# A change to a kernel

A Trainium2 kernel in raw Bass. Each change is traced through the code before it is run; then its result is given, and at the end why.

## The inputs

The reference program's inputs, by name, type and shape:

~~~text
L0_attn_data: float32 [8, 256, 512]
L0_attn_mask: int32 [512, 512]
L0_attn_weight: float32 [512, 512]
L0_attn_bias: float32 [512]
L0_ffn_router_weight: float32 [64, 512]
L0_ffn_router_bias: float32 [64]
L0_ffn_expert_bias: float32 [64, 512]
L1_attn_Wq: float32 [4096, 512]
L1_attn_Wk_down: float32 [256, 512]
L1_attn_Wv_down: float32 [256, 512]
L1_attn_Wk_up: float32 [1024, 256]
L1_attn_Wv_up: float32 [1024, 256]
L1_attn_Wo: float32 [512, 4096]
L1_ffn_gate_w: float32 [1376, 512]
L1_ffn_up_w: float32 [1376, 512]
L1_ffn_down_w: float32 [512, 1376]
L1_ffn_gate_scale: float32 []
L1_ffn_up_scale: float32 []
L1_ffn_down_scale: float32 []
~~~

## The kernel

This version passes the check below. Parts that the changes do not touch are left out, as marked.

~~~python
from contextlib import ExitStack
import concourse.bass as bass
from concourse import mybir
F32 = mybir.dt.float32
F32R = mybir.dt.float32r
I32 = mybir.dt.int32
ALU = mybir.AluOpType
ACT = mybir.ActivationFunctionType
AX_X = mybir.AxisListType.X
P = 128
HID = 512
KC = HID // P
BATCH, SEQ = 8, 256
TOKENS = BATCH * SEQ
TILES = TOKENS // P
EXPERTS = 64
# ... lines 17 to 19 left out
GROUP = 4
# ... lines 21 to 33 left out
def known(t):
    return isinstance(t, int)
def skewed(eng, depth, body, first=None, tail=None):
    if first is None:
        first = depth + depth % 2 + 2
    for i in range(first):
        body(i, i % 2, lambda k, i=i: i - k >= 0)
    with eng.Fori(first // 2, TILES // 2) as j:
        for par in range(2):
            body(2 * j + par, par, lambda k: True)
    for i in range(TILES, TILES + depth):
        body(i, i % 2, lambda k, i=i: i - k < TILES)
        if tail:
            tail(i - TILES)
class LayerNorm:
    def __init__(self, sb, sem, name, half, ready):
# ... lines 50 to 53 left out
        self.factors = sb(f"factors_{name}", [P, TILES, 2])
        self.half = half
        self.ready = ready
# ... lines 57 to 61 left out
    def stats(self, dve, src, t, par):
        dve.bn_stats(self.bn[:, par, :], src).then_inc(self.bn_done, 1)
    def aggregate(self, dve, t, par):
        wait_alone(dve, self.bn_done, t + 1, self.ready)
        dve.bn_aggr(self.mv[:, par, :], self.bn[:, par, :]).then_inc(self.mv_done, 1)
    def variance(self, dve, t, par):
        dve.wait_ge(self.mv_done, t + 1)
        dve.tensor_scalar(self.neg_mean[:, bass.ds(t, 1)], self.mv[:, par, 0:1], -1.0, None, ALU.mult)
        dve.tensor_scalar(self.ve[:, bass.ds(t, 1)], self.mv[:, par, 1:2], EPS, None, ALU.add).then_inc(self.ve_done, 1)
    def power(self, pool, t):
        pool.wait_ge(self.ve_done, t + 1)
        pool.tensor_tensor(self.factor(t, 0), self.ve[:, bass.ds(t, 1)], self.half, ALU.pow).then_inc(self.rstd_done, 1)
        pool.wait_ge(self.rstd_done, t + 1)
        pool.tensor_tensor(self.factor(t, 1), self.neg_mean[:, bass.ds(t, 1)], self.factor(t, 0), ALU.mult).then_inc(self.shift_done, 1)
# ... lines 76 to 80 left out
    def activate(self, act, out, src, t):
        act.wait_ge(self.shift_done, t + 1)
        return act.activation(out, src, ACT.Identity, bias=self.factor(t, 1), scale=self.factor(t, 0))
def wait_alone(eng, done, value, ready):
    if not known(value):
        eng.lower_val(value)
    eng.wait_ge(ready, 1)
    eng.wait_ge(done, value)
def tile_of(x, t):
    return x[:, bass.ds(t, 1), :].rearrange("p a f -> p (a f)")
def hi_part(act, parts, src):
    return act.activation(parts[HI], src, ACT.Copy)
def lo_part(dve, parts, src):
    return dve.tensor_tensor(parts[LO], src, parts[HI].bitcast(F32), ALU.subtract)
def build(nc, x_in, mask_t, w0_t, bias0, router_t, router_bias, expert_bias, kv_weights,
# ... lines 96 to 99 left out
    def sb(name, shape, dt=F32, stack=whole):
        return stack.enter_context(nc.sbuf_tensor(name, shape, dt))
# ... lines 102 to 107 left out
    with whole:
        x = sb("x", [P, TILES, HID])
        ident = sb("ident", [P, P])
        half = sb("half", [P, 1])
        consts = sem("consts")
        ln = [LayerNorm(sb, sem, f"ln{n}", half[:, 0:1], consts) for n in range(4)]
        with ExitStack() as held:
            h3 = split("h3", [P, KC, TOKENS], held)
            with ExitStack() as held_weights:
                kv_w = split("kv_w", [P, TILES, KV_PIECE], held_weights)
                router = RouterWeights(sb, sem, held_weights)
                block_sparse_linear(nc, sem, sb, ps, split, x, ident, half, consts, ln[0], x_in, mask_t, w0_t, bias0,
                                    lambda eng: router.load(eng, router_t, router_bias, expert_bias), kv_weights, kv_w)
                routed_bias_and_keys(nc, sem, sb, ps, split, x, ident, ln[1], ln[2], router, h3, kv_w, k_scr, v_scr)
            attention(nc, sem, sb, ps, split, x, ident, h3, wq_g, wo_g, k_scr, v_scr)
        feed_forward(nc, sem, sb, ps, split, x, ident, ln[3], gate_c, up_c, down_c, scales, out)
def block_sparse_linear(nc, sem, sb, ps, split, x, ident, half, consts, ln, x_in, mask_t, w0_t, bias0, load_next, kv_weights, kv_w):
    with ExitStack() as st:
# ... lines 126 to 133 left out
        ht = [split(f"h0t{n}", [P, KC, P], st) for n in range(2)]
        kv_raw = sb("kv_raw", [P, 2, KV_PIECE], F32, st)
        ps_t = ps("a_ps_t", [P, 2, HID], st)
# ... lines 137 to 144 left out
        h_done, t_done, hi_done, lo_done = sem("a_h_done"), sem("a_t_done"), sem("a_hi_done"), sem("a_lo_done")
        y_done, xb_done, x_done = sem("a_y_done"), sem("a_xb_done"), sem("a_x_done")
        kv_loaded = [sem(f"a_kv_loaded{n}") for n in range(2)]
        kv_hi, kv_lo = sem("a_kv_hi"), sem("a_kv_lo")
        with nc.Block() as block:
            @block.sync
            def _(sp):
                def load(t, par):
                    if not known(t) or t >= 2:
                        sp.wait_ge(x_loaded[par], 8 * (t - par))
                    sp.dma_start(x[:, bass.ds(t, 1), :], x_in[bass.ds(t * P, P), :].rearrange("(a p) f -> p a f", a=1)).then_inc(x_loaded[par], 16)
                def load_kv(t, par):
                    if not known(t) or t >= 2:
                        sp.wait_ge(kv_lo, t - 1)
                    sp.dma_start(kv_raw[:, bass.ds(par, 1), :], kv_weights[bass.ds(t, 1), :, :].rearrange("a p n -> p a n")).then_inc(kv_loaded[par], 16)
                def body(i, par, live):
                    if live(0):
                        load(i, par)
                    if live(4):
                        load_kv(i - 4, par)
                skewed(sp, 4, body)
            @block.scalar
            def _(act):
# ... lines 168 to 173 left out
                def body(i, par, live):
                    if live(2):
                        t, pt = i - 2, par
                        act.wait_ge(t_done, t + 1)
                        if not known(t) or t >= 2:
                            act.wait_ge(y_done, t - 1)
                        hi_part(act, [p[:, :, :] for p in ht[pt]], ps_t[:, pt, :].rearrange("p (c n) -> p c n", c=KC)).then_inc(hi_done, 1)
                    if live(1):
                        t, pt = i - 1, (par - 1) % 2
                        if not known(t) or t >= 2:
                            act.wait_ge(t_done, t - 1)
                        ln.activate(act, h[:, pt, :], tile_of(x, t), t).then_inc(h_done, 1)
                    if live(3):
                        t, pt = i - 3, (par - 3) % 2
                        act.wait_ge(kv_loaded[pt], 8 * (t - pt) + 16)
                        hi_part(act, [tile_of(w, t) for w in kv_w], kv_raw[:, pt, :]).then_inc(kv_hi, 1)
                skewed(act, 3, body)
            @block.gpsimd
            def _(pool):
                pool.memset(half[:, :], -0.5).then_inc(zeroed, 1)
                pool.memset(ident[:, :], 0.0).then_inc(zeroed, 1)
# ... lines 195 to 199 left out
                def body(i, par, live):
                    if live(2):
                        t = i - 2
                        pool.wait_ge(h_done, t + 1)
                        pool.tensor_tensor(tile_of(x, t), tile_of(x, t), bias[:, :], ALU.add).then_inc(xb_done, 1)
                    if live(0):
                        ln.power(pool, i)
                skewed(pool, 2, body)
            @block.vector
            def _(dve):
# ... lines 210 to 215 left out
                dve.tensor_reduce(row_sums[:, :], mask[:, :, :].rearrange("p c (n b) -> p (c n) b", b=BLOCK), AX_X, ALU.add).then_inc(rows_done, 1)
                dve.wait_ge(blocks_done, 1)
                dve.tensor_scalar(block_on[:, :], ps_b[:, 0:KC * HID // BLOCK], 0.0, None, ALU.is_gt).then_inc(on_done, 1)
# ... lines 219 to 221 left out
                dve.tensor_tensor(w_blocks, w_blocks, block_on[:, :].unsqueeze(2).to_broadcast([P, KC * HID // BLOCK, BLOCK]), ALU.mult).then_inc(masked, 1)
                dve.wait_ge(w_hi_done, 1)
                lo_part(dve, [w[:, :, :] for w in w0], w_raw[:, :, :]).then_inc(w_lo_done, 1)
                def body(i, par, live):
                    if live(4):
                        t, pt = i - 4, par
                        dve.wait_ge(y_done, t + 1)
                        dve.wait_ge(xb_done, t + 1)
                        dve.tensor_tensor(tile_of(x, t), ps_y[:, pt, :], tile_of(x, t), ALU.add).then_inc(x_done, 1)
                    if live(0):
                        dve.wait_ge(x_loaded[par], 8 * (i - par) + 16)
                        ln.stats(dve, x[:, bass.ds(i, 1), :], i, par)
                    if live(2):
                        t, pt = i - 2, par
                        dve.wait_ge(hi_done, t + 1)
                        lo_part(dve, [p[:, :, :] for p in ht[pt]], ps_t[:, pt, :].rearrange("p (c n) -> p c n", c=KC)).then_inc(lo_done, 1)
                    if live(0):
                        ln.aggregate(dve, i, par)
                    if live(4):
                        dve.wait_ge(kv_hi, i - 4 + 1)
                        lo_part(dve, [tile_of(w, i - 4) for w in kv_w], kv_raw[:, par, :]).then_inc(kv_lo, 1)
                    if live(0):
                        ln.variance(dve, i, par)
                skewed(dve, 4, body)
            @block.tensor
            def _(pe):
                pe.wait_ge(rows_done, 1)
                pe.wait_ge(const_done, 1)
                pe.matmul(ps_b[:, 0:KC * HID // BLOCK], same_block[:, :], row_sums[:, :], start=True, stop=True).then_inc(blocks_done, 1)
                pe.wait_ge(consts, 1)
                def body(i, par, live):
                    if live(2):
                        t, pt = i - 2, par
                        pe.wait_ge(h_done, t + 1)
                        if not known(t) or t >= 2:
                            pe.wait_ge(lo_done, t - 1)
                        for c in range(KC):
                            last = pe.transpose(ps_t[:, pt, c * P:(c + 1) * P], h[:, pt, c * P:(c + 1) * P], ident[:, :])
                        last.then_inc(t_done, 1)
                    if live(3):
                        t, pt = i - 3, (par - 3) % 2
                        if known(t) and t == 0:
                            pe.wait_ge(w_lo_done, 1)
                        pe.wait_ge(lo_done, t + 1)
                        if not known(t) or t >= 2:
                            pe.wait_ge(x_done, t - 1)
                        for c in range(KC):
                            for n, (a, b) in enumerate(PASSES):
                                last = pe.matmul(ps_y[:, pt, :], ht[pt][a][:, c, :], w0[b][:, c, :],
                                                 start=(c == 0 and n == 0), stop=(c == KC - 1 and n == 2))
                        last.then_inc(y_done, 1)
                skewed(pe, 3, body)
class RouterWeights:
    def __init__(self, sb, sem, stack):
        self.router = sb("router", [P, KC, EXPERTS], F32, stack)
        self.logit_bias = sb("r_bias", [P, EXPERTS], F32, stack)
        self.expert_bias = sb("e_bias", [P, HID], F32, stack)
        self.loaded = sem("b_loaded")
    def load(self, eng, router_t, router_bias, expert_bias):
        eng.dma_start(self.router[:, :, :], router_t.rearrange("(c p) n -> p c n", p=P)).then_inc(self.loaded, 16)
# ... lines 282 to 293 stand in the diff
        self.total = sb("r_total", [P, 2], F32, st)
        self.top = sb("r_top", [P, 2, 8], F32, st)
        self.rest = sb("r_rest", [P, 2, EXPERTS], F32, st)
        self.top_sum = sb("r_top_sum", [P, 2], F32, st)
        self.inv_total = sb("r_inv_total", [P, TILES], F32, st)
        self.weight_sum = sb("r_weight_sum", [P, 2], F32, st)
        self.one_zero = sb("r_one_zero", [P, 2], F32, st)
        self.combined = sb("r_combined", [P, 2, 2], F32, st)
        self.chosen = sb("r_chosen", [P, 2, P], F32, st)
        self.chosen_t = sb("r_chosen_t", [P, 2, P], F32, st)
        self.ps_t, self.ps_l, self.ps_m, self.ps_n = [bank[:, n, :] for n in range(4)]
        self.ps_c = self.ps_t
        for name in ("zeroed", "h_done", "t_done", "ht_done", "l_done", "lb_done", "max_done", "exp_done", "top_done",
                     "rest_done", "inv_done", "chosen_done", "sum_done", "combined_done", "scaled_done", "ct_done",
                     "ctc_done", "mix_done", "x_done", "h_next_done", "tn_done", "hi_done", "lo_done"):
            self.__dict__[name] = sem("b_" + name)
    def transposed(self):
        return self.ps_n.rearrange("p (c n) -> p c n", c=KC)
    def set_constants(self, pool):
        for n, (part, value) in enumerate(((self.one_zero[:, 0:1], 1.0), (self.one_zero[:, 1:2], 0.0),
                                           (self.weights.expert_bias[EXPERTS:P, :], 0.0), (self.chosen[:, :, EXPERTS:P], 0.0))):
            if n:
                pool.wait_ge(self.zeroed, n)
            pool.memset(part, value).then_inc(self.zeroed, 1)
    def await_constants(self, eng):
# ... lines 319 to 329 stand in the diff
            if not known(t) or t >= 2:
                act.wait_ge(self.chosen_done, t - 1)
# ... lines 332 to 338 stand in the diff
            act.wait_ge(self.ct_done, t + 1)
# ... lines 340 to 452 stand in the diff
            if not known(i) or i - 5 >= 0:
                pe.wait_ge(self.ctc_done, i - 5 + 1)
# ... lines 455 to 462 stand in the diff
        down = [("Z", quad, j, 0) for j in range(8)]
        flip = [("C", quad, jp, hg) for jp in range(4) for hg in range(2)]
        keys = [("K", quad, pair, g) for pair in range(2) for g in range(KV_HEADS)]
        values = [("V", quad, tile, part) for tile in range(8) for part in range(2)]
        tasks += down[0:4] + flip[0:2] + down[4:6] + flip[2:4] + down[6:8] + flip[4:6] + keys[0:2] + flip[6:8] + keys[2:] + values
    return tasks
def routed_bias_and_keys(nc, sem, sb, ps, split, x, ident, ln, ln_next, weights, h3, kv_w, k_scr, v_scr):
    SPAN = 4 * SEQ
    BANKS, STAGES = 4, 4
    DEPTH = RoutedBias.DEPTH
    tasks = kv_tasks()
    at = {task: n for n, task in enumerate(tasks)}
    hi_order = [n for n, task in enumerate(tasks) if task[0] != "Z"]
    lo_count = {n: k + 1 for k, n in enumerate(hi_order)}
    down_order = [n for n, task in enumerate(tasks) if task[0] == "Z"]
    down_count = {n: k + 1 for k, n in enumerate(down_order)}
    stage_order = [n for n, task in enumerate(tasks) if task[0] in "KV"]
    stage_count = {n: k for k, n in enumerate(stage_order)}
    with ExitStack() as st:
        whole_w = [w[:, :, :].rearrange("p a n -> p (a n)") for w in kv_w]
        down_w = [w[:, 0:KV_DOWN].rearrange("p (c n) -> p c n", c=KC) for w in whole_w]
        up_w = [[w[:, KV_DOWN + n * KV_UP:KV_DOWN + (n + 1) * KV_UP].rearrange("p (c n) -> p c n", c=2) for w in whole_w] for n in range(2)]
        z = sb("kv_z", [P, 2, KV_HEADS, 2, 2 * LATENT], F32, st)
        latent = split("latent", [P, 4, 4, KV_HEADS, BLOCK], st)
        bank = ps("kv_banks", [P, BANKS, HID], st)
        routed_bank = ps("b_banks", [P, 4, HID], st)
        with ExitStack() as shared:
            routed = RoutedBias(sem, sb, routed_bank, x, ident, ln, ln_next, weights, h3, shared)
        stage = [split(f"kv_stage{n}", [P, HID], st) for n in range(STAGES)]
        task_done, z_done, hi_done, lo_done = sem("kv_task_done"), sem("kv_z_done"), sem("kv_hi_done"), sem("kv_lo_done")
        stored = [sem(f"kv_stored{n}") for n in range(STAGES)]
        def freed(eng, n):
            before = n - BANKS
            if before >= 0:
                if before in down_count:
                    eng.wait_ge(z_done, down_count[before])
                else:
                    eng.wait_ge(lo_done, lo_count[before])
        def outlet(n):
            kind, quad, a, b = tasks[n]
            src = bank[:, n % BANKS, :]
            if kind == "C":
                return ([p[:, a, :, 4 * b:4 * b + 4, :].rearrange("p b h m -> p h b m") for p in latent],
# ... lines 506 to 513 stand in the diff
            def _(pool):
                routed.set_constants(pool)
                skewed(pool, DEPTH, lambda i, par, live: routed.pool_body(pool, i, par, live), first=DEPTH + DEPTH % 2)
            @block.sync
            def _(sp):
                for k, n in enumerate(stage_order):
                    kind, quad, a, b = tasks[n]
                    sp.wait_ge(lo_done, lo_count[n])
                    if k >= STAGES:
                        sp.wait_ge(stored[k % STAGES], 32 * (k // STAGES))
                    for part in (HI, LO):
                        src = stage[k % STAGES][part][:, :].bitcast(F32)
                        if kind == "K":
                            pair = 2 * quad + a
                            sp.dma_start(k_scr[b, part, :, pair * PAIR:(pair + 1) * PAIR], src).then_inc(stored[k % STAGES], 16)
                        else:
                            pair = 2 * quad + a // 4
                            sp.dma_start(v_scr[4 * b:4 * b + 4, pair, part, :, a % 4, :].rearrange("g p d -> p g d"),
                                         src.rearrange("p (g d) -> p g d", g=4)).then_inc(stored[k % STAGES], 16)
                for k in range(STAGES):
                    sp.wait_ge(stored[k], 32 * (len(stage_order) // STAGES))
            @block.scalar
            def _(act):
                def task(n):
                    kind, quad, a, b = tasks[n]
                    act.wait_ge(task_done, n + 1)
                    if kind == "Z":
                        before = [at[("C", q, jp, 1)] for q, jp in [(quad, a // 2 - 2) if a >= 4 else (quad - 1, a // 2 + 2)] if q >= 0]
                        if before:
                            act.wait_ge(task_done, before[0] + 1)
                        act.activation(z[:, a // 2 % 2, :, a % 2, :].rearrange("p h (t l) -> p h t l", t=2),
                                       bank[:, n % BANKS, :].rearrange("p (t h l) -> p h t l", t=2, h=KV_HEADS), ACT.Copy).then_inc(z_done, 1)
                    else:
                        if kind == "C" and quad == 1:
                            act.wait_ge(task_done, at[("K", 0, 1, KV_HEADS - 1) if a < 2 else ("V", 0, 7, 1)] + 1)
                        k = stage_count.get(n, 0)
                        if k >= STAGES:
                            act.wait_ge(stored[k % STAGES], 32 * (k // STAGES))
                        elif n in stage_count:
                            act.wait_ge(routed.lo_done, TILES)
                        parts, src = outlet(n)
                        hi_part(act, parts, src).then_inc(hi_done, 1)
                interleaved(act, routed.act_body, task)
            @block.vector
            def _(dve):
                routed.await_constants(dve)
                def task(n):
                    if n in lo_count:
                        dve.wait_ge(hi_done, lo_count[n])
                        parts, src = outlet(n)
                        lo_part(dve, parts, src).then_inc(lo_done, 1)
                interleaved(dve, routed.dve_body, task)
            @block.tensor
            def _(pe):
                routed.await_constants(pe)
                def task(n):
                    kind, quad, a, b = tasks[n]
                    freed(pe, n)
                    out = bank[:, n % BANKS, :]
                    if kind == "Z":
                        pe.wait_ge(routed.lo_done, (quad + 1) * TILES // 2)
                        for c in range(KC):
                            for m, (u, v) in enumerate(PASSES):
                                tokens = h3[u][:, c, quad * SPAN:(quad + 1) * SPAN].rearrange("p (n j) -> p n j", j=8)[:, :, a]
                                last = pe.matmul(out, tokens, down_w[v][:, c, :], start=(c == 0 and m == 0), stop=(c == KC - 1 and m == 2))
                    elif kind == "C":
                        pe.wait_ge(z_done, down_count[at[("Z", quad, 2 * a + 1, 0)]])
                        for h in range(4):
                            last = pe.transpose(out[:, h * P:(h + 1) * P], z[:, a % 2, 4 * b + h, :, :].rearrange("p j l -> p (j l)"), ident[:, :])
                    elif kind == "K":
                        if (a, b) == (0, 0):
                            pe.wait_ge(lo_done, lo_count[at[("C", quad, 1, 1)]])
                        for c in range(2):
                            for m, (u, v) in enumerate(PASSES):
                                last = pe.matmul(out, up_w[0][u][:, c, b * HEAD:(b + 1) * HEAD],
                                                 latent[v][:, c, 2 * a:2 * a + 2, :, :].rearrange("p b h m -> p (b h m)"),
                                                 start=(c == 0 and m == 0), stop=(c == 1 and m == 2))
                    else:
                        if (a, b) == (0, 0):
                            pe.wait_ge(lo_done, lo_count[at[("C", quad, 3, 1)]])
                        for c in range(2):
                            for m, (u, v) in enumerate(PASSES):
                                rows = latent[u][:, 2 + c, a // 2, 4 * (a % 2):4 * (a % 2) + 4, :].rearrange("p h m -> p (h m)")
                                last = pe.matmul(out, rows, up_w[1][v][:, c, b * HID:(b + 1) * HID],
                                                 start=(c == 0 and m == 0), stop=(c == 1 and m == 2))
                    last.then_inc(task_done, 1)
                interleaved(pe, routed.pe_body, task)
def attention(nc, sem, sb, ps, split, x, ident, h3, wq_g, wo_g, k_scr, v_scr):
    HEADS = 2 * GROUP
    with ExitStack() as st:
# ... lines 604 to 612 left out
        neg_max = sb("neg_max", [P, 2, GROUP, 2], F32, st)
# ... lines 614 to 619 left out
        ps_t = ps_s[:, 2:4, :]
# ... lines 621 to 628 left out
        exped, inv_done, normed = sem("exped"), sem("inv_done"), sem("normed")
        q_done, q_hi, q_read = sem("q_done"), sem("q_hi"), sem("q_read")
        t_done, t_hi, t_lo = sem("pt_done"), sem("pt_hi"), sem("pt_lo")
# ... lines 632 to 640 left out
        with nc.Block() as block:
            @block.sync
            def _(sp):
# ... lines 644 to 647 left out
                def group(g, first, last):
                    for p in range(PAIRS):
# ... lines 650 to 652 left out
                        for part in (HI, LO):
                            sp.dma_start(k[part][:, :, :].rearrange("p b n -> p (b n)").bitcast(F32), k_scr[bass.ds(g, 1), part, :, p * PAIR:(p + 1) * PAIR].rearrange("a p n -> p (a n)")).then_inc(k_loaded, 16)
                        if not (first and p == 0):
                            sp.wait_ge(pv_done, 4 * u)
                        for part in (HI, LO):
                            sp.dma_start(v[part][:, :, :].bitcast(F32), v_scr[bass.ds(g, 1), p, part, :, :, :].rearrange("a p t d -> p (a t) d")).then_inc(v_loaded, 16)
# ... lines 659 to 665 left out
            def _(pool):
# ... lines 667 to 670 left out
                def group(g, first, last):
                    for p in range(PAIRS):
# ... lines 673 to 677 left out
                        pool.tensor_tensor(k_first[:, :, :], parts[HI], parts[LO], ALU.add).then_inc(k_joined, 1)
                        for b in range(2):
                            for h in range(GROUP):
                                wait_alone(pool, inv_done, HEADS * u + GROUP * b + h + 1, mask_done)
                                pool.tensor_scalar(prob[:, b, h, 0:P], prob[:, b, h, 0:P], inv_sum[:, b, h, 0:1], 1.0, ALU.mult, ALU.mult)
                                pool.tensor_scalar(prob[:, b, h, P:3 * P], prob[:, b, h, P:3 * P], inv_sum[:, b, h, 1:2], 1.0,
                                                   ALU.mult, ALU.mult).then_inc(normed, 1)
                groups(pool, group)
            @block.scalar
            def _(act):
# ... lines 688 to 696 left out
                def group(g, first, last):
                    for p in range(PAIRS):
# ... lines 699 to 701 left out
                        def exponentials(b, h):
# ... lines 703 to 705 left out
                            act.activation(prob[:, b, h, P:3 * P], prob[:, b, h, P:3 * P], ACT.Exp, scale=-1.0,
                                           bias=neg_max[:, b, h, 1:2], accum_out=row_sum[:, b, h, 1:2]).then_inc(exped, 1)
# ... lines 708 to 714 left out
                        def prob_hi(b, blk):
                            act.wait_ge(t_done, 6 * u + 3 * b + blk + 1)
                            if not (start and b == 0):
                                act.wait_ge(pv_done, 4 * u + 2 * b - 1 + (blk > 0))
                            hi_part(act, [w[:, blk, :] for w in prob_t], ps_t[:, (b + blk) % 2, :]).then_inc(t_hi, 1)
# ... lines 720 to 758 left out
            def _(dve):
                def query_lo(h, count):
                    dve.wait_ge(q_hi, count)
                    by_tile = ps_q[:, h % 2, :].rearrange("p (b t n) -> p b t n", b=2, t=2)
                    lo_part(dve, [w[:, h, :, :] for w in q_second], by_tile[:, :, 1, :]).then_inc(q_read, 1)
                def add(u, p, b, half):
                    dve.wait_ge(y_done, 4 * u + 2 * b + half + 1)
                    t = 4 * p + 2 * b + half
                    dve.tensor_tensor(x[:, t, :], ps_q[:, half, :], x[:, t, :], ALU.add).then_inc(y_read, 1)
                def weight_lo(w, n, sets):
                    dve.wait_ge(w_hi, 4 * sets + n + 1)
                    lo_part(dve, [part[:, n, :] for part in w], raw[:, n, :]).then_inc(w_lo, 1)
                def group(g, first, last):
                    for p in range(PAIRS):
# ... lines 773 to 775 left out
                        def score(b, h):
                            if not start and h == 0:
                                dve.wait_ge(t_done, 6 * (u - 1) + 3 * b + 3)
# ... lines 779 to 781 left out
                            dve.tensor_tensor_reduce(out=prob[:, b, h, P:3 * P], in0=ps_s[:, h, 2 * P:4 * P], in1=causal[:, :], scale=-SCALE,
                                                     scalar=3.0e38, op0=ALU.add, op1=ALU.min, accum_out=neg_max[:, b, h, 1:2]).then_inc(scored, 1)
                        def inverse(b, h):
                            dve.wait_ge(exped, HEADS * u + GROUP * b + h + 1)
                            dve.reciprocal(inv_sum[:, b, h, :], row_sum[:, b, h, :]).then_inc(inv_done, 1)
# ... lines 787 to 791 left out
                        def prob_lo(b, blk):
                            dve.wait_ge(t_hi, 6 * u + 3 * b + blk + 1)
                            lo_part(dve, [w[:, blk, :] for w in prob_t], ps_t[:, (b + blk) % 2, :]).then_inc(t_lo, 1)
                        def out_lo(b, half):
                            dve.wait_ge(o_hi, 4 * u + 2 * b + half + 1)
                            lo_part(dve, [w[:, half, :, :].rearrange("p h n -> p (h n)") for w in o[b]], ps_o[:, half, :]).then_inc(o_lo, 1)
# ... lines 798 to 839 left out
            def _(pe):
# ... lines 841 to 846 left out
                def group(g, first, last):
                    for p in range(PAIRS):
# ... lines 849 to 876 left out
                        def flip(b, blk):
# ... lines 878 to 886 left out
                            done.then_inc(t_done, 1)
# ... lines 888 to 943 left out
def feed_forward(nc, sem, sb, ps, split, x, ident, ln, gate_c, up_c, down_c, scales, out):
    with ExitStack() as st:
# ... lines 946 to 950 left out
        ht = split("h3t", [P, KC, 4 * P], st)
# ... lines 952 to 959 left out
        h_done, t_done, h_hi, h_lo = sem("f_h_done"), sem("f_t_done"), sem("f_h_hi"), sem("f_h_lo")
        gate_done, up_done, silu_done, prod_done = sem("f_gate_done"), sem("f_up_done"), sem("f_silu_done"), sem("f_prod_done")
        inner_hi, inner_lo = sem("f_inner_hi"), sem("f_inner_lo")
        down_used, y_done, x_done, stored = sem("f_down_used"), sem("f_y_done"), sem("f_x_done"), sem("f_stored")
        LAST = GROUPS - 1
        weights = (gate, up, down)
# ... lines 966 to 975 left out
        with nc.Block() as block:
            @block.sync
            def _(sp):
# ... lines 979 to 984 left out
                def group(g, first, last):
                    for tt in range(4):
                        t = 4 * g + tt
                        sp.wait_ge(x_done, t + 1)
                        sp.dma_start(out[bass.ds(t * P, P), :].rearrange("(a p) f -> p a f", a=1), x[:, bass.ds(t, 1), :]).then_inc(stored, 16)
                groups(sp, group)
                sp.wait_ge(stored, 16 * TILES)
# ... lines 992 to 998 left out
            def _(act):
                def flipped(g):
                    for tt in range(4):
                        act.wait_ge(t_done, 4 * g + tt + 1)
                        ring = tt if known(g) and g == 0 else (FLIP + tt) % 4
                        hi_part(act, [w[:, :, tt * P:(tt + 1) * P] for w in ht], ps_r[:, ring, :].rearrange("p (c n) -> p c n", c=KC)).then_inc(h_hi, 1)
# ... lines 1005 to 1030 left out
            def _(dve):
                def normalize(g, tt):
# ... lines 1033 to 1038 left out
                    if not known(g) or g >= 1:
                        dve.wait_ge(t_done, 4 * (g - 1) + tt + 1)
                    ln.apply(dve, h[:, tt, :], tile, t).then_inc(h_done, 1)
                def flipped(g):
                    for tt in range(4):
                        dve.wait_ge(h_hi, 4 * g + tt + 1)
                        ring = tt if known(g) and g == 0 else (FLIP + tt) % 4
                        lo_part(dve, [w[:, :, tt * P:(tt + 1) * P] for w in ht], ps_r[:, ring, :].rearrange("p (c n) -> p c n", c=KC)).then_inc(h_lo, 1)
                def weight_lo(c):
                    for n, w in enumerate(weights):
                        dve.wait_ge(w_hi, 3 * c + n + 1)
                        lo_part(dve, piece(w, c), raw[n][:, :]).then_inc(w_lo, 1)
                def group(g, first, last):
                    for c in range(CHUNKS):
# ... lines 1053 to 1059 left out
                        dve.scalar_tensor_tensor(act_buf[:, :], ps_r[:, (2 * c + 1) % 4, :], scale[:, 1:2], act_buf[:, :],
                                                 ALU.mult, ALU.mult).then_inc(prod_done, 1)
                        dve.wait_ge(inner_hi, at + 1)
                        lo_part(dve, [w[:, :] for w in inner[c % 2]], act_buf[:, :]).then_inc(inner_lo, 1)
                    if not last:
                        flipped(g + 1)
                    for tt in range(4):
# ... lines 1067 to 1069 left out
                        dve.scalar_tensor_tensor(tile, ps_y[:, tt, :], scale[:, 2:3], tile, ALU.mult, ALU.add).then_inc(x_done, 1)
# ... lines 1071 to 1162 left out
~~~

## The check

Each version is built for the chip and then run in the instruction-level simulator with its race detector on. The run must end, and the outputs must be finite and agree with the reference within bounds. A version can fail by a data race, a semaphore race, a deadlock, NaN or inf, wrong values, a read of memory that it has not written, or a refusal by the build. The simulator fills memory that was never written with NaN and refuses most reads of bytes that still belong to an earlier tile.

## Change 1, to the kernel above

~~~diff
--- before.py
+++ after.py
@@ -282,12 +282,12 @@
         eng.dma_start(self.logit_bias[:, :], router_bias.partition_broadcast(P)).then_inc(self.loaded, 16)
         eng.dma_start(self.expert_bias[0:EXPERTS, :], expert_bias).then_inc(self.loaded, 16)
 class RoutedBias:
-    DEPTH = 9
+    DEPTH = 10
     def __init__(self, sem, sb, bank, x, ident, ln, ln_next, weights, h3, st):
         self.x, self.ident, self.ln, self.ln_next, self.weights, self.h3 = x, ident, ln, ln_next, weights, h3
-        self.h = sb("h1", [P, HID], F32, st)
-        self.ht = sb("h1t", [P, HID], F32, st)
-        self.h_next = sb("h2", [P, HID], F32, st)
+        self.h = sb("h1", [P, 2, HID], F32, st)
+        self.ht = sb("h1t", [P, 2, HID], F32, st)
+        self.h_next = sb("h2", [P, 2, HID], F32, st)
         self.logits = sb("logits", [P, 2, EXPERTS], F32, st)
         self.neg_max = sb("r_neg_max", [P, 2], F32, st)
         self.e = sb("r_exp", [P, 2, EXPERTS], F32, st)
@@ -319,11 +319,12 @@
         eng.wait_ge(self.zeroed, 4)
         eng.wait_ge(self.weights.loaded, 48)
     def pool_body(self, pool, i, par, live):
+        if live(7):
+            self.ln_next.power(pool, i - 7)
         if live(0):
             self.ln.power(pool, i)
-        if live(6):
-            self.ln_next.power(pool, i - 6)
     def act_body(self, act, i, par, live):
+        odd = (par - 1) % 2
         if live(4):
             t, pt = i - 4, par
             act.wait_ge(self.max_done, t + 1)
@@ -332,7 +333,7 @@
             act.activation(self.e[:, pt, :], self.logits[:, pt, :], ACT.Exp, bias=self.neg_max[:, pt:pt + 1],
                            accum_out=self.total[:, pt:pt + 1]).then_inc(self.exp_done, 1)
         if live(5):
-            t, pt = i - 5, (par - 5) % 2
+            t, pt = i - 5, odd
             act.wait_ge(self.combined_done, t + 1)
             act.activation(tile_of(self.x, t), tile_of(self.x, t), ACT.Identity, bias=self.combined[:, pt, 1:2],
                            scale=self.combined[:, pt, 0:1]).then_inc(self.scaled_done, 1)
@@ -340,113 +341,103 @@
             if not known(t) or t >= 2:
                 act.wait_ge(self.mix_done, t - 1)
             act.activation(self.chosen_t[:, pt, :], self.ps_c[:, 0:P], ACT.Copy).then_inc(self.ctc_done, 1)
-        if live(7):
-            t = i - 7
-            if not known(t) or t >= 1:
-                act.wait_ge(self.tn_done, t)
-            self.ln_next.activate(act, self.h_next[:, :], tile_of(self.x, t), t).then_inc(self.h_next_done, 1)
+        if live(8):
+            t, pt = i - 8, par
+            if not known(t) or t >= 2:
+                act.wait_ge(self.tn_done, t - 1)
+            self.ln_next.activate(act, self.h_next[:, pt, :], tile_of(self.x, t), t).then_inc(self.h_next_done, 1)
+        if live(1):
+            t, pt = i - 1, odd
+            if not known(t) or t >= 2:
+                act.wait_ge(self.t_done, t - 1)
+            self.ln.activate(act, self.h[:, pt, :], tile_of(self.x, t), t).then_inc(self.h_done, 1)
         if live(2):
-            t = i - 2
+            t, pt = i - 2, par
             act.wait_ge(self.t_done, t + 1)
-            if not known(t) or t >= 1:
-                act.wait_ge(self.l_done, t)
-            act.activation(self.ht[:, :], self.ps_t, ACT.Copy).then_inc(self.ht_done, 1)
-        if live(1):
-            t = i - 1
-            if not known(t) or t >= 1:
-                act.wait_ge(self.t_done, t)
-            self.ln.activate(act, self.h[:, :], tile_of(self.x, t), t).then_inc(self.h_done, 1)
-        if live(8):
-            t = i - 8
+            if not known(t) or t >= 2:
+                act.wait_ge(self.l_done, t - 1)
+            act.activation(self.ht[:, pt, :], self.ps_t, ACT.Copy).then_inc(self.ht_done, 1)
+        if live(9):
+            t = i - 9
             act.wait_ge(self.tn_done, t + 1)
             hi_part(act, [p[:, :, bass.ds(t * P, P)] for p in self.h3], self.transposed()).then_inc(self.hi_done, 1)
     def dve_body(self, dve, i, par, live):
-        p4, p3, p6 = par, (par - 3) % 2, par
-        t3, t4, t6 = i - 3, i - 4, i - 6
+        odd = (par - 1) % 2
+        t3, t4, t6, t7 = i - 3, i - 4, i - 6, i - 7
+        if live(7):
+            self.ln_next.stats(dve, self.x[:, bass.ds(t7, 1), :], t7, odd)
+        if live(0):
+            self.ln.stats(dve, self.x[:, bass.ds(i, 1), :], i, par)
+        if live(7):
+            self.ln_next.aggregate(dve, t7, odd)
         if live(4):
             wait_alone(dve, self.exp_done, t4 + 1, self.ln.ready)
-            dve.max(self.top[:, p4, :], self.e[:, p4, :]).then_inc(self.top_done, 1)
+            dve.max(self.top[:, par, :], self.e[:, par, :]).then_inc(self.top_done, 1)
         if live(0):
-            self.ln.stats(dve, self.x[:, bass.ds(i, 1), :], i, par)
+            self.ln.aggregate(dve, i, par)
+        if live(7):
+            self.ln_next.variance(dve, t7, odd)
         if live(4):
             wait_alone(dve, self.top_done, t4 + 1, self.ln.ready)
-            dve.match_replace(self.rest[:, p4, :], self.top[:, p4, :], self.e[:, p4, :], 0.0).then_inc(self.rest_done, 1)
+            dve.match_replace(self.rest[:, par, :], self.top[:, par, :], self.e[:, par, :], 0.0).then_inc(self.rest_done, 1)
+        if live(0):
+            self.ln.variance(dve, i, par)
+        if live(4):
+            dve.reduce_sum(self.top_sum[:, par:par + 1], self.top[:, par, :], AX_X)
+            dve.reciprocal(self.inv_total[:, bass.ds(t4, 1)], self.total[:, par:par + 1]).then_inc(self.inv_done, 1)
+            dve.wait_ge(self.rest_done, t4 + 1)
+            if not known(t4) or t4 >= 2:
+                dve.wait_ge(self.ct_done, t4 - 1)
+            dve.tensor_tensor(self.chosen[:, par, 0:EXPERTS], self.e[:, par, :], self.rest[:, par, :], ALU.subtract).then_inc(self.chosen_done, 1)
+            dve.wait_ge(self.inv_done, t4 + 1)
+            dve.tensor_tensor(self.weight_sum[:, par:par + 1], self.top_sum[:, par:par + 1], self.inv_total[:, bass.ds(t4, 1)], ALU.mult).then_inc(self.sum_done, 1)
         if live(6):
             dve.wait_ge(self.mix_done, t6 + 1)
             dve.wait_ge(self.scaled_done, t6 + 1)
             dve.scalar_tensor_tensor(tile_of(self.x, t6), self.ps_m, self.inv_total[:, bass.ds(t6, 1)], tile_of(self.x, t6),
                                      ALU.mult, ALU.add).then_inc(self.x_done, 1)
         if live(4):
-            dve.reduce_sum(self.top_sum[:, p4:p4 + 1], self.top[:, p4, :], AX_X)
-            dve.reciprocal(self.inv_total[:, bass.ds(t4, 1)], self.total[:, p4:p4 + 1]).then_inc(self.inv_done, 1)
-            dve.wait_ge(self.rest_done, t4 + 1)
-            if not known(t4) or t4 >= 2:
-                dve.wait_ge(self.ct_done, t4 - 1)
-            dve.tensor_tensor(self.chosen[:, p4, 0:EXPERTS], self.e[:, p4, :], self.rest[:, p4, :], ALU.subtract).then_inc(self.chosen_done, 1)
-        if live(0):
-            self.ln.aggregate(dve, i, par)
-        if live(9):
-            t = i - 9
-            dve.wait_ge(self.hi_done, t + 1)
-            lo_part(dve, [p[:, :, bass.ds(t * P, P)] for p in self.h3], self.transposed()).then_inc(self.lo_done, 1)
-        if live(4):
-            dve.wait_ge(self.inv_done, t4 + 1)
-            dve.tensor_tensor(self.weight_sum[:, p4:p4 + 1], self.top_sum[:, p4:p4 + 1], self.inv_total[:, bass.ds(t4, 1)], ALU.mult).then_inc(self.sum_done, 1)
-        if live(0):
-            self.ln.variance(dve, i, par)
-        if live(6):
-            wait_alone(dve, self.x_done, t6 + 1, self.ln.ready)
-            self.ln_next.stats(dve, self.x[:, bass.ds(t6, 1), :], t6, p6)
-        if live(4):
             dve.wait_ge(self.sum_done, t4 + 1)
             if not known(t4) or t4 >= 2:
                 dve.wait_ge(self.scaled_done, t4 - 1)
-            dve.scalar_tensor_tensor(self.combined[:, p4, :], self.ln.factors[:, bass.ds(t4, 1), :].rearrange("p t n -> p (t n)"),
-                                     self.weight_sum[:, p4:p4 + 1], self.one_zero[:, :], ALU.mult, ALU.add).then_inc(self.combined_done, 1)
+            dve.scalar_tensor_tensor(self.combined[:, par, :], self.ln.factors[:, bass.ds(t4, 1), :].rearrange("p t n -> p (t n)"),
+                                     self.weight_sum[:, par:par + 1], self.one_zero[:, :], ALU.mult, ALU.add).then_inc(self.combined_done, 1)
         if live(3):
             dve.wait_ge(self.l_done, t3 + 1)
             if not known(t3) or t3 >= 2:
                 dve.wait_ge(self.exp_done, t3 - 1)
-            dve.tensor_tensor(self.logits[:, p3, :], self.ps_l[:, 0:EXPERTS], self.weights.logit_bias[:, :], ALU.add).then_inc(self.lb_done, 1)
-        if live(6):
-            self.ln_next.aggregate(dve, t6, p6)
+            dve.tensor_tensor(self.logits[:, odd, :], self.ps_l[:, 0:EXPERTS], self.weights.logit_bias[:, :], ALU.add).then_inc(self.lb_done, 1)
+        if live(10):
+            t = i - 10
+            dve.wait_ge(self.hi_done, t + 1)
+            lo_part(dve, [p[:, :, bass.ds(t * P, P)] for p in self.h3], self.transposed()).then_inc(self.lo_done, 1)
         if live(3):
             dve.wait_ge(self.lb_done, t3 + 1)
-            dve.tensor_reduce(self.neg_max[:, p3:p3 + 1], self.logits[:, p3, :], AX_X, ALU.max, negate=True).then_inc(self.max_done, 1)
+            dve.tensor_reduce(self.neg_max[:, odd:odd + 1], self.logits[:, odd, :], AX_X, ALU.max, negate=True).then_inc(self.max_done, 1)
+    def pe_body(self, pe, i, par, live):
+        odd = (par - 1) % 2
+        if live(5):
+            pe.wait_ge(self.chosen_done, i - 5 + 1)
+            if live(3):
+                pe.wait_ge(self.ht_done, i - 3 + 1)
+            else:
+                pe.wait_ge(self.ht_done, TILES)
+            pe.transpose(self.ps_c[:, 0:P], self.chosen[:, odd, :], self.ident[:, :]).then_inc(self.ct_done, 1)
         if live(6):
-            self.ln_next.variance(dve, t6, p6)
-    def pe_body(self, pe, i, par, live):
-        if live(6):
-            t, pt = i - 6, par
+            t = i - 6
             pe.wait_ge(self.ctc_done, t + 1)
             if not known(t) or t >= 1:
                 pe.wait_ge(self.x_done, t)
-            pe.matmul(self.ps_m, self.chosen_t[:, pt, :], self.weights.expert_bias[:, :], start=True, stop=True).then_inc(self.mix_done, 1)
-        if live(5):
-            t, pt = i - 5, (par - 5) % 2
-            pe.wait_ge(self.chosen_done, t + 1)
-            if live(3):
-                pe.wait_ge(self.ht_done, i - 3 + 1)
-            elif known(i) and i - 3 >= TILES:
-                pe.wait_ge(self.ht_done, TILES)
-            pe.transpose(self.ps_c[:, 0:P], self.chosen[:, pt, :], self.ident[:, :]).then_inc(self.ct_done, 1)
+            pe.matmul(self.ps_m, self.chosen_t[:, par, :], self.weights.expert_bias[:, :], start=True, stop=True).then_inc(self.mix_done, 1)
         if live(3):
             t = i - 3
             pe.wait_ge(self.ht_done, t + 1)
             if not known(t) or t >= 1:
                 pe.wait_ge(self.lb_done, t)
             for c in range(KC):
-                last = pe.matmul(self.ps_l[:, 0:EXPERTS], self.ht[:, c * P:(c + 1) * P], self.weights.router[:, c, :],
+                last = pe.matmul(self.ps_l[:, 0:EXPERTS], self.ht[:, odd, c * P:(c + 1) * P], self.weights.router[:, c, :],
                                  start=(c == 0), stop=(c == KC - 1))
             last.then_inc(self.l_done, 1)
-        if live(8):
-            t = i - 8
-            pe.wait_ge(self.h_next_done, t + 1)
-            if not known(t) or t >= 1:
-                pe.wait_ge(self.lo_done, t)
-            for c in range(KC):
-                last = pe.transpose(self.ps_n[:, c * P:(c + 1) * P], self.h_next[:, c * P:(c + 1) * P], self.ident[:, :])
-            last.then_inc(self.tn_done, 1)
         if live(2):
             t = i - 2
             pe.wait_ge(self.h_done, t + 1)
@@ -455,8 +446,16 @@
             elif t >= 1:
                 pe.wait_ge(self.ht_done, t)
             for c in range(KC):
-                last = pe.transpose(self.ps_t[:, c * P:(c + 1) * P], self.h[:, c * P:(c + 1) * P], self.ident[:, :])
+                last = pe.transpose(self.ps_t[:, c * P:(c + 1) * P], self.h[:, par, c * P:(c + 1) * P], self.ident[:, :])
             last.then_inc(self.t_done, 1)
+        if live(9):
+            t = i - 9
+            pe.wait_ge(self.h_next_done, t + 1)
+            if not known(t) or t >= 1:
+                pe.wait_ge(self.lo_done, t)
+            for c in range(KC):
+                last = pe.transpose(self.ps_n[:, c * P:(c + 1) * P], self.h_next[:, odd, c * P:(c + 1) * P], self.ident[:, :])
+            last.then_inc(self.tn_done, 1)
 def kv_tasks():
     tasks = []
     for quad in range(2):
@@ -506,8 +505,10 @@
                         src.rearrange("p (h b m) -> p h b m", h=4, b=4))
             return [p[:, :] for p in stage[stage_count[n] % STAGES]], src
         def interleaved(eng, body, task):
-            skewed(eng, DEPTH, lambda i, par, live: body(eng, i, par, live), first=DEPTH + DEPTH % 2, tail=task)
-            for n in range(DEPTH, len(tasks)):
+            begin = DEPTH - TILES // 2 - 1
+            skewed(eng, DEPTH, lambda i, par, live: body(eng, i, par, live), first=DEPTH + DEPTH % 2,
+                   tail=lambda n: task(n - begin) if n >= begin else None)
+            for n in range(DEPTH - begin, len(tasks)):
                 task(n)
         with nc.Block() as block:
             @block.gpsimd
~~~

### Trace

**1. Hunks, in order.**
- `DEPTH` goes 9 → 10. `h`, `ht` and `h_next` become `[P, 2, HID]`.
- Pool: `ln_next.power` moves from lag 6 to lag 7 and now precedes `ln.power`.
- ACT: lag 5 uses `odd`. `h_next` moves from lag 7 to 8, `hi_part` from lag 8 to 9, and lag 1 now precedes lag 2. Waits on `tn_done`, `t_done` and `l_done` drop by one.
- DVE: the body is reordered. `ln_next.stats/aggregate/variance` move from lag 6 to 7, and `lo_part` from lag 9 to 10. The block `wait_alone(dve, self.x_done, t6 + 1, ...)` is removed.
- PE: reordered. The `ps_n` transposes move from lag 8 to 9 and go last.
- `interleaved`: the tail tasks start at `begin`.

**2. Space.** Do the doubled buffers enlarge the peak? The three take 3 × 4096 = 12288 bytes. `logits`, `e` and `rest` add 1536, `chosen` and `chosen_t` add 2048, and the small ones add 8+8+64+8+64+8+8+16 = 184. The sum is 16056 bytes. These live in `shared`, which closes before `stage` is allocated. `stage` holds 4 stages × 2 parts × 2048 = 16384 bytes, already larger, so the peak does not visibly grow. The `stage` aliasing is guarded by `act.wait_ge(routed.lo_done, TILES)`. Count 16 comes from DVE body 25, the last link of tile 15's chain.

**3. Interleaving.** `begin` = 10 − 8 − 1 = 1. Bodies 16..25 call tail(0..9), so tasks 0..8 run there, and `range(9, len(tasks))` runs the rest. None is lost or repeated. PE task 0 follows body 17 and waits `lo_done >= 8`. DVE body 17 does tile 17 − 10 = 7, which gives count 8. That body needs `mix_done` 12 from PE body 17 (already issued) and `hi_done` 8 from ACT body 16. There is no cycle. Task 8 needs bank 0 freed by the `lo_part` of task 4, which DVE does after body 21; PE issues task 8 after body 25.

**4. Deadlock in a middle body i.**
- PE lag 5 waits `ht_done` i−2 (ACT body i−1) and `chosen_done` i−4 (DVE body i, earlier than its PE-dependent waits).
- DVE's chosen waits `exp_done` i−3 from ACT body i lag 4, which waits `max_done` i−3 from DVE body i−1.
- ACT lag 5 waits `combined_done` i−4, from DVE body i−1.
- PE lag 6 waits `x_done` i−6, from DVE body i−1.
- PE lag 9 waits `lo_done` i−9, meaning tile i−10 in DVE body i. That waits `hi_done` i−9 from ACT body i−1.
- ACT lag 9 waits `tn_done` i−8 from PE body i, which needs `h_next_done` i−8 from ACT body i−1.

Every edge goes to an earlier body or an earlier point, so there is no deadlock.

**5. Double buffers.** `h[:, pt]` for tile t is rewritten after `t_done >= t-1`, meaning tile t−2 was transposed. `ht` waits `l_done >= t-1` and `h_next` waits `tn_done >= t-1`, on the same arithmetic. Parities agree: lag 9 reads `odd`, and lag 8 wrote `par` one body earlier for the same tile. `ps_n` stays single and is rewritten after `lo_done >= t`.

**6. Bank shared by `ps_c` and `ps_t`.** PE lag 5 waits `ht_done` i−2, so tile i−3 has left the bank. When lag 3 is dead it waits `TILES`. The lag 2 transposes wait `ctc_done, i - 5 + 1`. Closed.

**7. Removed wait on `x_done`.** Previously `ln_next.stats` followed `wait_alone(dve, self.x_done, t6 + 1, ...)`. Now DVE writes `tile_of(self.x, t6)` in body i−1, and body i opens with `self.ln_next.stats(dve, self.x[:, bass.ds(t7, 1), :], ...)`. `stats` itself contains only `bn_stats(...).then_inc`. What orders the read after the write? In a middle body, lag 3 follows the write: the `logits` op increments `lb_done`, and `dve.wait_ge(self.lb_done, t3 + 1)` waits for it. DVE is a strict FIFO, so that later op's completion covers the x write, the same reliance as `reduce_sum` before `inv_done`. For body 6 into 7, `lb_done >= 4` covers it. Up to body 18, tile 15 is still live at lag 3, and `lb_done >= 16` covers the write of x[12].

**8. The drain, body 19 into 20.** Lag 3 is dead, since 19 − 3 = 16. DVE issues in order:
- the write of x[13], incrementing `x_done` to 14;
- `sum_done >= 16`, whose increment was issued before the x write;
- `scaled_done >= 14`, an ACT increment for tile 13 that the x write itself already needed;
- `combined` for tile 15;
- `hi_done >= 10` and `lo_part` of tile 9;
- task 2, a Z, where DVE does nothing;
- body 20: `bn_stats` of x[13].

No DVE-completion wait stands between write and read. Does `hi_done` 10 carry it indirectly? That is tile 12, not 13. So it does not.

**9. The next two drain trips.** Body 20 writes x[14] (`x_done` 15). What follows is `hi_done >= 11`, from PE body 19, which through its `lo_done >= 10` knew only `x_done` 14. Body 21 opens with stats of x[14]. Body 21 writes x[15] (`x_done` 16). Then come `hi_done >= 12` and the kv wait for task 4; PE task 4 follows body 21, where lag 6 waits `x_done >= 15`. Nobody has waited for `x_done` 16 itself before body 22 reads x[15], but lag 9 of PE body 21 waits `lo_done >= 12`, which DVE issues after that write, and the kv wait for task 4 carries this back to DVE. The trips for x[13] and x[14] lack an order; the one for x[15] has it.

**10. Does issue order suffice?** The Trainium skill's Vector-engine page says the pipeline drain does not make a same-engine read-after-write safe, and that a semaphore is treated as needed. It also records that one intervening DVE op removed the stale read in one measurement, so values may come out right. That is an observation about timing, not an ordering edge. The code itself keeps waits such as `rest_done` and `sum_done` across intervening ops.

**11. Other DVE moves.** `aggregate` waits `bn_done`, `variance` waits `mv_done`, and `weight_sum` keeps `inv_done`. `combined` keeps `sum_done` and `scaled_done`. These hold. Pool's new order matches DVE's, with `ln_next.variance` before `ln.variance`.

**12. Weighing.** Build, space, counts and progress close. What remains is the unordered DVE write and read of x tiles 13 and 14 in the drain, present on every schedule. With the race detector on, a data race is forecast. The remaining doubt is whether the detector counts same-engine distance as order.

Verdict before the run: it fails with a data race (chance of passing: 27 in 100).

### Result

The version failed with a data race.

~~~text
PsumBankConflict: PSUM bank conflict (core 0): PE WRITE(b_banks) and the earlier Activation READ(b_banks) both use PSUM bank 4, partitions 0-31, and nothing orders them: the earlier instruction is Activation instruction #150 and engine PE is only synchronized with Activation instructions through #148.
Prior Instruction I-1553 : ACT Activation wait:S[b_mix_done]>=12 out=[dt.float32@r_chosen_t_set+128:[[256, 128], [1, 128]]] in=[dt.float32@b_banks_set:[[2048, 128], [1, 128]], 0, 1, 0] func=ActivationFunctionType.Copy  update:S[b_ctc_done]++1
Current Instruction I-2932 :  PE Matmult wait:S[b_ht_done]>=16 out=[dt.float32@b_banks_set:[[2048, 128], [1, 128]]] in=[dt.float32@ident_set:[[128, 128], [1, 128]], dt.float32@r_chosen_set:[[256, 128], [1, 128]]] start_tensor_calc=True stop_tensor_calc=True is_transpose=True tile_size=(128, 128) tile_position=(0, 0)  update:S[b_ct_done]++1
~~~

## Trying a fix

The Activation read waits `b_mix_done` >= 12, so it copies tile 13 out of `ps_c`. The PE write waits `b_ht_done` >= 16, the `else` arm, and reads even-parity `chosen`: tile 14, body 19. Step 6 is wrong there. Only the lag 2 wait on `ctc_done` lets lag 5 reuse the bank one body later, and its last run, in body 17, gives 13. Body 18 lag 6 repeats 13; body 19 reaches 14 only after the transpose. Moving lag 5 ahead of lag 6 exposed this. Tile 15 in body 20 has the same hole. A repair can supply `ctc_done` >= i - 5 before those two transposes; the `else` arm runs exactly there and keeps the new order. Steps 7 to 9's drain hole on `x_done` is mended too.

~~~diff
--- before.py
+++ after.py
@@ -366,4 +366,6 @@
         t3, t4, t6, t7 = i - 3, i - 4, i - 6, i - 7
         if live(7):
+            if not live(3):
+                wait_alone(dve, self.x_done, t7 + 1, self.ln.ready)
             self.ln_next.stats(dve, self.x[:, bass.ds(t7, 1), :], t7, odd)
         if live(0):
@@ -423,4 +425,5 @@
             else:
                 pe.wait_ge(self.ht_done, TILES)
+                pe.wait_ge(self.ctc_done, i - 5)
             pe.transpose(self.ps_c[:, 0:P], self.chosen[:, odd, :], self.ident[:, :]).then_inc(self.ct_done, 1)
         if live(6):
~~~

Bodies 19 and 20 now wait for 14 and 15 copies, which ACT issues in bodies 18 and 19 from transposes PE issued there, so no cycle arises. The DVE waits, in bodies 19 to 22, ask for writes issued one body earlier. Buffers and counts stay as they were. The remaining risk is a later fault, in the drain or the overlapped tail tasks, that the first failure hid; the recounted waits show none. Chance of passing: 88 in 100.

The patched version passed the check.

The run confirms both hunks together; the patched version was not run on a chip. The copies of tiles 13 and 14 now precede the next write of their bank, so the fault is cured, and the new block order and doubled buffers stay. The `x_done` hunk was not tested alone and so is not proven. Its wait in body 19 adds nothing, since `lb_done` 16 already covers tile 12. No other printed place needs mending. One word of the try is too strong: "Only". While lag 3 is alive, lag 5's own wait for `ht_done` i−2 also covers the copy of tile i−6, because in body i−1 ACT issues that copy before the `ht` copy of tile i−3.

## Why change 1 failed

Engines that touch one PSUM bank and quadrant must be ordered, a read before the next write included. The rule comes from the message and the Trainium skill's PSUM page. Before the change, `pe_body` ran lag 6 first, and its own `ctc_done` wait ordered the copy even where lag 2 was dead. That page reports wrong data from collisions on chip, so an overlap harms there. This kernel on a chip: not run.

The trace in hindsight. The outcome was reached by a wrong cause: steps 7 to 9 blamed DVE's x tiles, but the message names `b_banks`.

Step 6 is false in its "Closed." The lag 2 wait on `ctc_done` that it quotes is absent once lag 2 dies. The `TILES` that lag 5 then waits for on `ht_done` is reached in ACT body 17, before the copy of tile 13 in ACT body 18. Step 12's "What remains is" the x race is false for the same reason: the bank conflict also remained and came up first. Step 4 misplaces one edge: `chosen_done` i−4 is tile i−5, which DVE's lag 4 does in body i−1, not in body i. That edge still goes to an earlier body, so the step's finding of no deadlock stands.

The gap of steps 8 and 9 holds: no DVE wait covers `x_done` 14 and 15 before the reads of x[13] and x[14]. The patched version closes this gap with its `x_done` wait under `if not live(3):`. Whether the detector would flag the gap alone is not run.

To carry over. When blocks of a skewed pipeline are reordered around a shared PSUM bank, recount in the drain which wait still orders each reader before the next writer, because a wait inside a lag that has died, or one whose count has reached its end, orders no later reader.
